# Start-up reordering in the routed MLP kernel: zero fills moved between engines, constants regrouped on GpSimd, class table built in one compare, first x transpose issued later

A Trainium2 kernel in raw Bass, reviewed for correctness before it was run.

## The reference

~~~python
import numpy as np
import jax
import jax.numpy as jnp
def _softmax(x, axis=-1):
    return jax.nn.softmax(x, axis=axis)
def _gelu(x):
    return jax.nn.gelu(x, approximate=True)
def _silu(x):
    return jax.nn.silu(x)
def _sigmoid(x):
    return jax.nn.sigmoid(x)
def _layernorm(x, axis=-1, eps=1e-05):
    m = jnp.mean(x, axis=axis, keepdims=True)
    v = jnp.var(x, axis=axis, keepdims=True)
    return (x - m) / jnp.sqrt(v + eps)
def _scatter_add(tgt, idx, src, axis=0):
    return tgt.at[idx].add(src)
def _segment_sum(src, seg, n):
    return jax.ops.segment_sum(src, seg, n)
kernel_name = 'mk_cond_seq_d1_seqx_r4_6f64ac'
def setup_inputs(seed: int=0):
    np.random.seed(seed)
    _w = jnp.asarray
    def _rec_inputs():
        import jax
        import jax.numpy as jnp
        _rk = jax.random.key(seed)
        x = -7.109e-05 + 0.9999 * jax.random.normal(jax.random.fold_in(_rk, 1), (64, 64, 256), jnp.float32)
        _lenS = 64 - jax.random.randint(jax.random.fold_in(_rk, 7), (64,), 0, max(1, 64 // 4) + 1, jnp.int32)
        _lenS2 = 64 - jax.random.randint(jax.random.fold_in(_rk, 8), (64,), 0, max(1, 64 // 4) + 1, jnp.int32)
        itok_B_0_2 = jax.random.randint(jax.random.fold_in(_rk, 11), (64,), 0, 3, jnp.int32)
        return (x, itok_B_0_2)
    x, itok_B_0_2 = _rec_inputs()
    def _L0_cond_setup():
        import jax, jax.numpy as jnp
        import numpy as np
        H = 256
        EPS = 1e-05
        def _gelu(x):
            return jax.nn.gelu(x, approximate=False)
        key = jax.random.key(seed)
        ks = jax.random.split(key, 16)
        s = 1.0 / np.sqrt(H)
        inp = {'x': jax.random.normal(ks[0], (64, 256, H), dtype=jnp.float32), 'condition': jax.random.randint(ks[1], (64,), 0, 3), 'w1_nr': jax.random.normal(ks[2], (H, H), dtype=jnp.float32) * s, 'b1_nr': jnp.zeros((H,), dtype=jnp.float32), 'w2_nr': jax.random.normal(ks[3], (H, H), dtype=jnp.float32) * s, 'b2_nr': jnp.zeros((H,), dtype=jnp.float32), 'w1_tsr': jax.random.normal(ks[4], (H, H), dtype=jnp.float32) * s, 'b1_tsr': jnp.zeros((H,), dtype=jnp.float32), 'w2_tsr': jax.random.normal(ks[5], (H, H), dtype=jnp.float32) * s, 'b2_tsr': jnp.zeros((H,), dtype=jnp.float32), 'w1_sr': jax.random.normal(ks[6], (H, 2 * H), dtype=jnp.float32) * s, 'b1_sr': jnp.zeros((2 * H,), dtype=jnp.float32), 'w2_sr': jax.random.normal(ks[7], (2 * H, H), dtype=jnp.float32) * (1.0 / np.sqrt(2 * H)), 'b2_sr': jnp.zeros((H,), dtype=jnp.float32), 'w3_sr': jax.random.normal(ks[8], (H, H), dtype=jnp.float32) * s, 'b3_sr': jnp.zeros((H,), dtype=jnp.float32), 'gamma': jnp.ones((H,), dtype=jnp.float32), 'beta': jnp.zeros((H,), dtype=jnp.float32)}
        return inp
    _L0_cond_all = _L0_cond_setup()
    _L0_cond_in = {k: v for k, v in _L0_cond_all.items() if k in ('w1_nr', 'b1_nr', 'w2_nr', 'b2_nr', 'w1_tsr', 'b1_tsr', 'w2_tsr', 'b2_tsr', 'w1_sr', 'b1_sr', 'w2_sr', 'b2_sr', 'w3_sr', 'b3_sr', 'gamma', 'beta')}
    del _L0_cond_all
    return {'x': x, 'itok_B_0_2': itok_B_0_2, 'L0_cond_w1_nr': _L0_cond_in['w1_nr'], 'L0_cond_b1_nr': _L0_cond_in['b1_nr'], 'L0_cond_w2_nr': _L0_cond_in['w2_nr'], 'L0_cond_b2_nr': _L0_cond_in['b2_nr'], 'L0_cond_w1_tsr': _L0_cond_in['w1_tsr'], 'L0_cond_b1_tsr': _L0_cond_in['b1_tsr'], 'L0_cond_w2_tsr': _L0_cond_in['w2_tsr'], 'L0_cond_b2_tsr': _L0_cond_in['b2_tsr'], 'L0_cond_w1_sr': _L0_cond_in['w1_sr'], 'L0_cond_b1_sr': _L0_cond_in['b1_sr'], 'L0_cond_w2_sr': _L0_cond_in['w2_sr'], 'L0_cond_b2_sr': _L0_cond_in['b2_sr'], 'L0_cond_w3_sr': _L0_cond_in['w3_sr'], 'L0_cond_b3_sr': _L0_cond_in['b3_sr'], 'L0_cond_gamma': _L0_cond_in['gamma'], 'L0_cond_beta': _L0_cond_in['beta']}
def reference(x, itok_B_0_2, L0_cond_w1_nr, L0_cond_b1_nr, L0_cond_w2_nr, L0_cond_b2_nr, L0_cond_w1_tsr, L0_cond_b1_tsr, L0_cond_w2_tsr, L0_cond_b2_tsr, L0_cond_w1_sr, L0_cond_b1_sr, L0_cond_w2_sr, L0_cond_b2_sr, L0_cond_w3_sr, L0_cond_b3_sr, L0_cond_gamma, L0_cond_beta):
    import jax
    import jax.numpy as jnp
    def _L0_cond_ref(x, condition, w1_nr, b1_nr, w2_nr, b2_nr, w1_tsr, b1_tsr, w2_tsr, b2_tsr, w1_sr, b1_sr, w2_sr, b2_sr, w3_sr, b3_sr, gamma, beta):
        import jax, jax.numpy as jnp
        import numpy as np
        H = 256
        EPS = 1e-05
        def _gelu(x):
            return jax.nn.gelu(x, approximate=False)
        out_nr = _gelu(jnp.einsum('bth,hk->btk', x, w1_nr) + b1_nr)
        out_nr = jnp.einsum('bth,hk->btk', out_nr, w2_nr) + b2_nr
        out_tsr = _gelu(jnp.einsum('bth,hk->btk', x, w1_tsr) + b1_tsr)
        out_tsr = jnp.einsum('bth,hk->btk', out_tsr, w2_tsr) + b2_tsr
        h = _gelu(jnp.einsum('bth,hk->btk', x, w1_sr) + b1_sr)
        h = _gelu(jnp.einsum('bth,hk->btk', h, w2_sr) + b2_sr)
        out_sr = jnp.einsum('bth,hk->btk', h, w3_sr) + b3_sr
        c = condition[:, None, None]
        out = jnp.where(c == 0, out_nr, jnp.where(c == 1, out_tsr, jnp.where(c == 2, out_sr, jnp.zeros_like(x))))
        y = x + out
        mu = jnp.mean(y, axis=-1, keepdims=True)
        var = jnp.mean((y - mu) ** 2, axis=-1, keepdims=True)
        return (y - mu) * jax.lax.rsqrt(var + EPS) * gamma + beta
    x = _L0_cond_ref(x, itok_B_0_2, L0_cond_w1_nr, L0_cond_b1_nr, L0_cond_w2_nr, L0_cond_b2_nr, L0_cond_w1_tsr, L0_cond_b1_tsr, L0_cond_w2_tsr, L0_cond_b2_tsr, L0_cond_w1_sr, L0_cond_b1_sr, L0_cond_w2_sr, L0_cond_b2_sr, L0_cond_w3_sr, L0_cond_b3_sr, L0_cond_gamma, L0_cond_beta)
    return x
_drawn_inputs = setup_inputs
def setup_inputs(seed=0):
    import zlib
    import numpy as np
    out = dict(_drawn_inputs(seed))
    spreads = {'L0_cond_b1_nr': (0.0, 0.1),
     'L0_cond_b2_nr': (0.0, 0.1),
     'L0_cond_b1_tsr': (0.0, 0.1),
     'L0_cond_b2_tsr': (0.0, 0.1),
     'L0_cond_b1_sr': (0.0, 0.414),
     'L0_cond_b2_sr': (0.0, 0.279),
     'L0_cond_b3_sr': (0.0, 0.1),
     'L0_cond_gamma': (1.0, 0.2),
     'L0_cond_beta': (0.0, 0.1)}
    factors = {}
    for name, (base, spread) in spreads.items():
        noise = np.random.default_rng([zlib.crc32(name.encode()), seed]).standard_normal(out[name].shape)
        drawn = base * np.exp(spread * noise) if base else spread * noise
        out[name] = jnp.asarray(drawn.astype(out[name].dtype))
    for name, factor in factors.items():
        out[name] = (out[name] * factor).astype(out[name].dtype)
    return out
~~~

## The kernel before

This version passed the check below.

Parts that the change does not touch are left out, as marked.

~~~python
from contextlib import ExitStack
import concourse.bass as bass
from concourse import mybir
ALU = mybir.AluOpType
ACT = mybir.ActivationFunctionType
AX = mybir.AxisListType
F32 = mybir.dt.float32
F32R = mybir.dt.float32r
I32 = mybir.dt.int32
U32 = mybir.dt.uint32
P = 128
EPS = 1e-5
NONE, SR, TSR, NR, HALF_TSR, HALF_NR, EMPTY = range(7)
ROUTES = 4
def build_cond_mlp(nc, x, cond, w1_nr, b1_nr, w2_nr, b2_nr, w1_tsr, b1_tsr, w2_tsr, b2_tsr,
                   w1_sr, b1_sr, w2_sr, b2_sr, w3_sr, b3_sr, gamma, beta, out):
    B, T, H = x.shape
    KT = H // P
    HT = w1_sr.shape[1] // P
    PER = 512 // T
    TT = PER * T // P
    ROWS = P // PER
    SLOTS = B // PER + ROUTES - 2
    GROUPS = SLOTS + 1
    MIN_GROUPS = B // PER
    NROWS = B * ROWS
    PLACES = SLOTS * PER
    POOL_TT = TT - 1
    HPER, HTT, HROWS = PER // 2, TT // 2, 2 * ROWS
    HNROWS = B * HROWS
    FAR = 1024.0
    assert KT == 2 and HT == 4 and TT * ROWS == T and TT == 4 and B % PER == 0
    with ExitStack() as ctx:
        def sb(name, shape, dt=F32):
            return ctx.enter_context(nc.sbuf_tensor(name, shape, dt))
        def sem(name):
            return ctx.enter_context(nc.semaphore(name))
# ... lines 38 to 104 left out
        zeros = sb("zeros", [1, ROUTES + 2])
        ends = sb("ends", [1, ROUTES + 2])
        ended = sb("ended", [1, GROUPS, ROUTES + 2])
        cls_f = sb("cls_f", [1, GROUPS])
        cls_tab = sb("cls_tab", [1, GROUPS], I32)
        xs = [sb(f"xs{s}", [P, TT, H]) for s in range(SLOTS)]
        xs_half = sb("xs_half", [P, HTT, H])
        x_hi = [sb(f"x_hi{p}", [P, KT, 512], F32R) for p in range(2)]
        x_lo = [sb(f"x_lo{p}", [P, KT, 512], F32R) for p in range(2)]
        h_hi = sb("h_hi", [P, HT, 512], F32R)
        h_lo = sb("h_lo", [P, HT, 512], F32R)
        f_hi = [sb(f"f_hi{p}", [P, KT, 512], F32R) for p in range(2)]
        f_lo = [sb(f"f_lo{p}", [P, KT, 512], F32R) for p in range(2)]
        stats = sb("stats", [P, TT, 6])
        neg_mean = sb("neg_mean", [P, GROUPS, TT])
        var_eps = sb("var_eps", [P, GROUPS, TT])
        rstd = sb("rstd", [P, GROUPS, TT])
        shift = sb("shift", [P, SLOTS, TT])
        def psum(name, banks):
            return ctx.enter_context(nc.psum_tensor(name, [P, banks, 512], F32))
        ps_x = psum("ps_x", KT)
        ps_a = [psum(f"ps_a{m}", 1) for m in range(2)]
        ps_b = psum("ps_b", 1)
# ... lines 128 to 130 left out
        w_in = [sem(f"w_in{i}") for i in range(7)]
        rows_in = sem("rows_in")
        bf_in = sem("bf_in")
        bias_in = sem("bias_in")
        seeded = sem("seeded")
        bcast_in = sem("bcast_in")
        consts = sem("consts")
        pool_step = sem("pool_step")
        zeroed = sem("zeroed")
        dve_step = sem("dve_step")
        own_done = sem("own_done")
        counts_ps = sem("counts_ps")
        place_done = sem("place_done")
        rows_ps = sem("rows_ps")
        load_idx_done = sem("load_idx_done")
        store_idx_done = sem("store_idx_done")
        at_place_done = sem("at_place_done")
        places_ps = sem("places_ps")
        place_tab_done = sem("place_tab_done")
# ... lines 150 to 156 left out
        w_lo_done = sem("w_lo_done")
        wf_lo_done = sem("wf_lo_done")
        ident_done = sem("ident_done")
        x_loaded = [sem(f"x_loaded{s}") for s in range(SLOTS)]
# ... lines 161 to 184 left out
        ORDER_CONSTS, CONSTS = 10, 17
        WARM = 10
        EARLY = 3
        HID = 6
        SHORT, SHORT_STEP = (4, 6), (4, 2)
# ... lines 190 to 199 left out
        W_F = [wf_part(0, SR, w3_sr), wf_part(1, TSR, w2_tsr), wf_part(2, NR, w2_nr)]
# ... lines 201 to 230 left out
        def store_half_part(eng, seq_regs, taken_regs, g, first):
# ... lines 232 to 235 left out
            for j in range(HPER // 2):
                rows = slice((first + j) * HROWS, (first + j + 1) * HROWS)
                eng.dma_start(out[bass.ds(seqs[j], 1), :, :].rearrange("a (q t) h -> (a q) t h", t=HTT),
                              xs_half[rows, :, :], cond=(taken[j] > 0)).then_inc(stored_last, 16)
        def each_step(eng, cls, step, half, finish):
            def end(s):
                with eng.If(cls[s] < EMPTY):
# ... lines 243 to 245 left out
            for s in range(SLOTS + 1):
                if s < MIN_GROUPS:
                    step(s)
                elif s < SLOTS:
                    with eng.If(cls[s] > NR):
# ... lines 251 to 257 left out
                    with eng.Else():
                        step(s)
                else:
                    with eng.If(cls[s - 1] < HALF_TSR):
# ... lines 262 to 278 left out
                    half_part(n)
                with eng.Else():
                    pass
        @block.sync
        def _(sp):
            sp.dma_start(cond_col[:, :], cond.rearrange("(b a) -> b a", a=1)).then_inc(cond_in, 16)
            for i in (0, 1):
                sp.dma_start(W_L1[i][0], W_L1[i][1]).then_inc(w_in[i], 16)
            sp.dma_start(W_F[0][0], W_F[0][1]).then_inc(w_in[4], 16)
            sp.wait_ge(zeroed, 2)
            for r, b in ((SR, b3_sr), (TSR, b2_tsr), (NR, b2_nr)):
                sp.dma_start(bf_raw[:, r * H:(r + 1) * H], b.rearrange("(a n) -> a n", a=1).broadcast_to([2, H])
                             ).then_inc(bf_in, 16)
            for dst, b in ((gamma_b, gamma), (beta_b, beta)):
                sp.dma_start(dst[:, :], b.rearrange("(a n) -> a n", a=1).broadcast_to([P, H])
                             ).then_inc(bcast_in, 16)
            sp.wait_ge(x_loaded[0], 16)
            for i in (2, 3):
                sp.dma_start(W_L1[i][0], W_L1[i][1]).then_inc(w_in[i], 16)
            for i in (1, 2):
                sp.dma_start(W_F[i][0], W_F[i][1]).then_inc(w_in[4 + i], 16)
            for r, b in ((SR, b3_sr), (TSR, b2_tsr), (NR, b2_nr)):
                sp.dma_start(bias_b[:, r * H:(r + 1) * H], b.rearrange("(a n) -> a n", a=1).broadcast_to([P, H])
                             ).then_inc(bias_in, 16)
            sp.wait_ge(tab_done, 1)
            cls = load_classes(sp, "sp_cls")
            seq_regs = [sp.alloc_register(f"sp_seq{j}") for j in range(PER // 2)]
            taken_regs = [sp.alloc_register(f"sp_taken{j}") for j in range(PER // 2)]
            def sp_finish(g):
                store_part(sp, seq_regs, taken_regs, g - 1, 0)
                for s in range(g + 1):
                    if s != g - 1:
                        sp.wait_ge(stored[s], 16)
            def sp_half(g):
                store_half_part(sp, seq_regs, taken_regs, g, 0)
                sp.sem_inc(stored_last, 16 * (PER - HPER))
                for s in range(g):
                    sp.wait_ge(stored[s], 16)
            each_step(sp, cls, lambda s: None, sp_half, sp_finish)
            sp.wait_ge(stored_last, 16 * PER)
        @block.gpsimd
        def _(pool):
            nc.gpsimd.iota(route_id[:, :], [[-1, ROUTES]], base=NR, channel_multiplier=0,
                           allow_small_or_imprecise_dtypes=True).then_inc(consts, 1)
            nc.gpsimd.memset(ones_b[:, :], 1.0).then_inc(consts, 1)
            nc.gpsimd.memset(tri[:, :], 1.0).then_inc(pool_step, 1)
            nc.gpsimd.memset(bias_rows[:, :], 0.0).then_inc(zeroed, 1)
            pool.wait_ge(pool_step, 1)
            nc.gpsimd.affine_select(out=tri[:, :], in_=tri[:, :], compare_op=ALU.is_ge, fill=0.0,
                                    base=-1, pattern=[[1, B]], channel_multiplier=-1).then_inc(consts, 1)
            for first, n, base_at in ((0, TSR, 0), (TSR, 1, HPER), (NR, ROUTES - NR, 0)):
                nc.gpsimd.iota(steps_of[:, first:first + n, :], [[0, n], [PER, PER]], base=base_at,
                               channel_multiplier=0, allow_small_or_imprecise_dtypes=True).then_inc(consts, 1)
            nc.gpsimd.iota(full[:, :], [[PER, PER]], base=PER, channel_multiplier=0,
                           allow_small_or_imprecise_dtypes=True).then_inc(consts, 1)
            nc.gpsimd.iota(slot_id[:, :], [[1, GROUPS]], base=0, channel_multiplier=0,
                           allow_small_or_imprecise_dtypes=True).then_inc(consts, 1)
            nc.gpsimd.iota(row_place[:, :], [[1, PER], [0, ROWS]], base=0, channel_multiplier=0,
                           allow_small_or_imprecise_dtypes=True).then_inc(consts, 1)
            nc.gpsimd.iota(row_val[:, :], [[0, PER], [1, ROWS]], base=-NROWS, channel_multiplier=ROWS,
                           allow_small_or_imprecise_dtypes=True).then_inc(consts, 1)
            nc.gpsimd.iota(minus_row[:, :], [[0, 1]], base=0, channel_multiplier=-1,
                           allow_small_or_imprecise_dtypes=True).then_inc(consts, 1)
            nc.gpsimd.memset(ident[:, :], 0.0).then_inc(pool_step, 1)
            pool.wait_ge(pool_step, 2)
            nc.gpsimd.affine_select(out=ident[:, :], in_=ident[:, :], compare_op=ALU.not_equal, fill=1.0,
                                    base=0, pattern=[[-1, P]], channel_multiplier=1).then_inc(consts, 1)
            nc.gpsimd.memset(bf_raw[:, NONE * H:(NONE + 1) * H], 0.0).then_inc(zeroed, 1)
            nc.gpsimd.memset(bias_b[:, NONE * H:(NONE + 1) * H], 0.0).then_inc(zeroed, 1)
            nc.gpsimd.iota(place_id[:, :], [[1, PLACES]], base=0, channel_multiplier=0,
                           allow_small_or_imprecise_dtypes=True).then_inc(consts, 1)
            nc.gpsimd.iota(seq_ones[:, 0:1], [[0, 1]], base=0, channel_multiplier=1,
                           allow_small_or_imprecise_dtypes=True).then_inc(consts, 1)
            nc.gpsimd.memset(seq_ones[:, 1:2], 1.0).then_inc(consts, 1)
            nc.gpsimd.iota(half_row_place[:, :], [[1, HPER], [0, HROWS]], base=0, channel_multiplier=0,
                           allow_small_or_imprecise_dtypes=True).then_inc(consts, 1)
            nc.gpsimd.iota(half_row_val[:, :], [[0, HPER], [1, HROWS]], base=-HNROWS, channel_multiplier=HROWS,
                           allow_small_or_imprecise_dtypes=True).then_inc(consts, 1)
            nc.gpsimd.memset(half[:, :], -0.5).then_inc(pool_step, 1)
            x_rows = x.rearrange("b (q t) h -> (b q) (t h)", t=TT)
            out_rows = out.rearrange("b (q t) h -> (b q) (t h)", t=TT)
            half_x_rows = x.rearrange("b (q t) h -> (b q) (t h)", t=HTT)
            def gather(s):
                nc.gpsimd.indirect_dma_start(
                    out=xs[s][:, :, :].rearrange("p t h -> p (t h)"), out_offset=None, in_=x_rows,
                    in_offset=bass.IndirectOffsetOnAxis(ap=load_idx[:, s:s + 1], axis=0)
                ).then_inc(x_loaded[s], 16)
            none = slice(NONE * KT * H, (NONE + 1) * KT * H)
            for w in (wf_hi, wf_lo):
                nc.gpsimd.memset(w[:, none].bitcast(F32), 0.0).then_inc(wf_lo_done, 1)
            pool.wait_ge(load_idx_done, 1)
            for s in range(EARLY):
                gather(s)
            pool.wait_ge(w_lo_done, 2)
            for i, (raw, _, hi, lo) in enumerate(W_F):
                pool.wait_ge(wf_hi_done, i + 1)
                nc.gpsimd.tensor_tensor(lo.rearrange("p k n -> p (k n)"), raw.rearrange("p k n -> p (k n)"),
                                        hi.bitcast(F32).rearrange("p k n -> p (k n)"), ALU.subtract
                                        ).then_inc(wf_lo_done, 1)
            for s in range(EARLY, SLOTS):
                gather(s)
            pool.wait_ge(half_idx_done, 1)
            nc.gpsimd.indirect_dma_start(
                out=xs_half[:, :, :].rearrange("p t h -> p (t h)"), out_offset=None, in_=half_x_rows,
                in_offset=bass.IndirectOffsetOnAxis(ap=half_load_idx[:, 0:1], axis=0)).then_inc(half_loaded, 16)
            pool.wait_ge(bcast_in, 16 * 2)
            pool.wait_ge(pool_step, 3)
            pool.wait_ge(tab_done, 1)
            cls = load_classes(pool, "pool_cls")
            last_row = pool.alloc_register("last_row")
            pool.reg_mov(last_row, NROWS - 1)
            def root(g, n=TT):
                pool.wait_ge(mv_done, g + 1)
                nc.gpsimd.tensor_tensor(rstd[:, g, 0:n], var_eps[:, g, 0:n], half[:, 0:n], ALU.pow
                                        ).then_inc(rstd_step, 1)
            def shifted(g):
                pool.wait_ge(rstd_step, g + 1)
                nc.gpsimd.tensor_tensor(shift[:, g, :], rstd[:, g, :], neg_mean[:, g, :], ALU.mult
                                        ).then_inc(rstd_done, 1)
            def times_gamma(g, n, z_count):
                tiles = xs[g][:, 0:n, :]
                pool.wait_ge(z_done, TT * g + z_count)
                nc.gpsimd.tensor_tensor(tiles, tiles, spread(gamma_b, n), ALU.mult).then_inc(gam_pool, 1)
            def plus_beta(g, n):
                tiles = xs[g][:, 0:n, :]
                pool.wait_ge(gam_pool, g + 1)
                nc.gpsimd.tensor_tensor(tiles, tiles, spread(beta_b, n), ALU.add).then_inc(o_pool, 1)
            def scatter(g, last):
                if g == 0:
                    pool.wait_ge(store_idx_done, 1)
                if not last:
                    pool.wait_ge(o_pool, g + 1)
                pool.wait_ge(o_dve, 2 * (g + 1))
                nc.gpsimd.indirect_dma_start(
                    out=out_rows, out_offset=bass.IndirectOffsetOnAxis(ap=store_idx[:, g:g + 1], axis=0),
                    in_=xs[g][:, :, :].rearrange("p t h -> p (t h)"), in_offset=None,
                    bounds_check=last_row, oob_is_err=False).then_inc(stored[g], 16)
            def pool_group(g):
# ... lines 417 to 431 left out
            def pool_half(g):
# ... lines 433 to 437 left out
                scatter(g - 1, True)
            each_step(pool, cls, pool_step_of, pool_half, pool_finish)
        @block.scalar
        def _(act):
            act.wait_ge(zeroed, 1)
            for row, b in ((4 * SR, b1_sr), (4 * TSR, b1_tsr), (4 * NR, b1_nr), (14, b2_sr)):
                n = b.shape[0] // P
                act.dma_start(bias_rows[row:row + n, :], b.rearrange("(m p) -> m p", p=P)).then_inc(rows_in, 16)
            act.wait_ge(consts, CONSTS)
            nc.scalar.activation(warm[:, :], ident[0:1, 0:1], ACT.Gelu)
            nc.scalar.activation(ident_r[:, :], ident[:, :], ACT.Copy).then_inc(ident_done, 1)
            def w_high(i):
                act.wait_ge(w_in[i], 16)
                nc.scalar.activation(W_L1[i][2], W_L1[i][0], ACT.Copy).then_inc(w_hi_done, 1)
            def wf_high(i):
                act.wait_ge(w_in[4 + i], 16)
                nc.scalar.activation(W_F[i][2], W_F[i][0], ACT.Copy).then_inc(wf_hi_done, 1)
            def other_routes():
                for i in (2, 3):
                    w_high(i)
                for i in (1, 2):
                    wf_high(i)
            def x_high(g):
                act.wait_ge(xT_ready, upto_x(g))
                nc.scalar.activation(x_hi[g % 2][:, :, :], ps_x[:, :, :], ACT.Copy).then_inc(x_hi_done, 1)
            def x_high_half(g):
                act.wait_ge(xT_ready, upto_x(g))
                nc.scalar.activation(x_hi[g % 2][:, :, 0:HTT * P], ps_x[:, :, 0:HTT * P], ACT.Copy
                                     ).then_inc(x_hi_done, 1)
            def seed(g):
                if g == 0:
                    act.wait_ge(zeroed, 3)
                    act.wait_ge(bias_in, 16 * 3)
                else:
                    act.wait_ge(y_done, g)
                b_at = act.snap(cls[g].with_bounds(max_val=NR) * H)
                nc.scalar.activation(
                    ps_f[:, :, :].rearrange("p b (t h) -> p (b t) h", t=2),
                    bias_b[:, bass.ds(b_at, H)].rearrange("p (a h) -> p a h", a=1).broadcast_to([P, TT, H]),
                    ACT.Copy).then_inc(seeded, 1)
            def gelu(bank, hi, bias, nth, count):
                act.wait_ge(mm_ready, nth)
# ... lines 480 to 495 left out
                    z(g, t, ps_z[:, 0, (t - 2) * H:(t - 1) * H])
                for t in (0, 1):
                    z(g, t, xs[g][:, t, :])
            def normed_second(g):
                act.wait_ge(rstd_done, g + 1)
                for t in range(TT):
                    z(g, t, xs[g][:, t, :] if t < 2 else ps_a[0][:, 0, (t - 2) * H:(t - 1) * H])
            seq_regs = [act.alloc_register(f"act_seq{j}") for j in range(PER // 2)]
            taken_regs = [act.alloc_register(f"act_taken{j}") for j in range(PER // 2)]
            w_high(0)
            w_high(1)
            wf_high(0)
            act.wait_ge(bf_in, 16 * 3)
            nc.scalar.activation(bf_round[:, :], bf_raw[:, :], ACT.Copy).then_inc(bf_rounded, 1)
            act.wait_ge(bias_done, 1)
            act.wait_ge(tab_done, 1)
            cls = load_classes(act, "act_cls")
            for kt in range(KT):
                act.wait_ge(xT_ready, kt + 1)
                nc.scalar.activation(x_hi[0][:, kt, :], ps_x[:, kt, :], ACT.Copy).then_inc(x_hi_done, 1)
            def act_step(s):
                f = f_hi[s % 2]
# ... lines 518 to 554 left out
                store_half_part(act, seq_regs, taken_regs, g, HPER // 2)
            each_step(act, cls, act_step, act_half, act_finish)
        @block.vector
        def _(dve):
            step = [0]
            def chain(ins):
                step[0] += 1
                ins.then_inc(dve_step, 1)
                dve.wait_ge(dve_step, step[0])
            nc.vector.memset(zeros[:, :], 0.0)
            nc.vector.memset(bf_parts[:, :].bitcast(F32), 0.0)
            nc.vector.memset(ones2[:, :].bitcast(F32), 1.0)
            nc.vector.memset(warm_x[:, :].bitcast(F32), 1.0)
            dve.wait_ge(cond_in, 16)
            chain(nc.vector.tensor_scalar(key[:, :], cond_col[:, :].bitcast(U32), float(NR), None, ALU.min))
            dve.wait_ge(consts, ORDER_CONSTS)
            nc.vector.tensor_scalar(own[:, :], route_id[:, :], key[:, 0:1], None, ALU.is_equal
                                    ).then_inc(own_done, 1)
            nc.vector.tensor_scalar(before[:, :], route_id[:, :], key[:, 0:1], None, ALU.is_gt)
            nc.vector.tensor_scalar(tsr_far[:, :], key[:, :], float(NR - TSR), FAR, ALU.is_equal, ALU.mult
                                    ).then_inc(dve_step, 1)
            step[0] += 1
            dve.wait_ge(own_done, 1)
            dve.wait_ge(counts_ps, 1)
            nc.vector.tensor_tensor(rank_of[:, :], ranks_pt, own[:, :], ALU.mult).then_inc(dve_step, 1)
            nc.vector.tensor_tensor(
                over[:, :, :], counts_pt.rearrange("b (r a) -> b r a", a=1).broadcast_to([B, ROUTES, PER]),
                steps_of[:, :, :], ALU.is_gt).then_inc(dve_step, 1)
            step[0] += 2
            dve.wait_ge(dve_step, step[0] - 1)
            nc.vector.tensor_reduce(rank[:, :], rank_of[:, :], AX.X, ALU.add).then_inc(dve_step, 1)
            dve.wait_ge(dve_step, step[0])
            nc.vector.tensor_tensor(
                over_before[:, :, :], over[:, :, :],
                before[:, :].rearrange("b (r a) -> b r a", a=1).broadcast_to([B, ROUTES, PER]), ALU.mult
            ).then_inc(dve_step, 1)
            nc.vector.tensor_scalar(past_tsr[:, :], over[:, TSR, :], 0.0, tsr_far[:, 0:1], ALU.is_equal, ALU.mult
                                    ).then_inc(dve_step, 1)
            step[0] += 3
            dve.wait_ge(dve_step, step[0] - 2)
            nc.vector.tensor_scalar(passed[:, 0, :], full[:, :], rank[:, 0:1], None, ALU.is_le).then_inc(dve_step, 1)
            dve.wait_ge(dve_step, step[0])
            nc.vector.scalar_tensor_tensor(out=passed[:, 1, :], in0=steps_of[:, 0, :], scalar=rank[:, 0:1],
                                           in1=past_tsr[:, :], op0=ALU.is_le, op1=ALU.mult).then_inc(dve_step, 1)
            nc.vector.tensor_reduce(base[:, :], over_before[:, :, :], AX.XY, ALU.add).then_inc(dve_step, 1)
            step[0] += 3
            dve.wait_ge(dve_step, step[0] - 1)
            chain(nc.vector.tensor_reduce(nth[:, :], passed[:, :, :], AX.XY, ALU.add))
            chain(nc.vector.scalar_tensor_tensor(out=in_place[:, :], in0=nth[:, :], scalar=-float(PER),
                                                 in1=rank[:, :], op0=ALU.mult, op1=ALU.add))
            nc.vector.tensor_scalar(in_slot[:, :], slot_id[:, 0:SLOTS], base[:, 0:1], nth[:, 0:1],
                                    ALU.subtract, ALU.is_equal).then_inc(place_done, 1)
            nc.vector.scalar_tensor_tensor(out=row_at[:, :], in0=row_place[:, :], scalar=in_place[:, 0:1],
                                           in1=row_val[:, :], op0=ALU.is_equal, op1=ALU.mult
                                           ).then_inc(place_done, 1)
            nc.vector.tensor_reduce(kinds[:, 0:NR], over[:, 0:NR, :], AX.X, ALU.add).then_inc(dve_step, 1)
            nc.vector.tensor_copy(cnt[:, :], counts_pt).then_inc(dve_step, 1)
            step[0] += 2
            dve.wait_ge(rows_ps, 1)
            nc.vector.tensor_scalar(load_idx[:, :], rows_pt, float(NROWS), float(NROWS - 1), ALU.add, ALU.min
                                    ).then_inc(load_idx_done, 1)
            nc.vector.tensor_scalar(store_idx[:, :], rows_pt, float(NROWS), None, ALU.add
                                    ).then_inc(store_idx_done, 1)
            dve.wait_ge(dve_step, step[0])
            chain(nc.vector.tensor_scalar(kinds[:, HALF_TSR:HALF_TSR + 1], kinds[:, TSR:TSR + 1], float(PER),
                                          cnt[:, TSR:TSR + 1], ALU.mult, ALU.is_lt))
            chain(nc.vector.tensor_scalar(nr_slack[:, :], kinds[:, HALF_TSR:HALF_TSR + 1], -float(HPER), float(HPER),
                                          ALU.mult, ALU.add))
            chain(nc.vector.tensor_scalar(over_nr[:, :], steps_of[:, 0, :], nr_slack[:, 0:1], cnt[:, NR:NR + 1],
                                          ALU.add, ALU.is_lt))
            chain(nc.vector.tensor_reduce(kinds[:, NR:NR + 1], over_nr[:, :], AX.X, ALU.add))
            chain(nc.vector.tensor_scalar(kinds[:, HALF_NR:HALF_NR + 1], kinds[:, NR:NR + 1], float(PER),
                                          cnt[:, NR:NR + 1], ALU.mult, ALU.is_lt))
            chain(nc.vector.tensor_tensor_scan(ends[:, :], kinds[0:1, :], zeros[:, :], 0.0, ALU.add, ALU.add))
            for r in range(ROUTES + 2):
                nc.vector.tensor_scalar(ended[:, :, r], slot_id[0:1, :], ends[:, r:r + 1], None, ALU.is_ge
                                        ).then_inc(dve_step, 1)
            step[0] += ROUTES + 2
            dve.wait_ge(dve_step, step[0])
            chain(nc.vector.tensor_reduce(cls_f[:, :], ended[:, :, :], AX.X, ALU.add))
            nc.vector.tensor_copy(cls_tab[:, :], cls_f[:, :]).then_inc(tab_done, 1)
            dve.wait_ge(rows_t, 1)
            nc.vector.tensor_copy(bias_cols[:, :], bias_pt).then_inc(bias_done, 1)
            def half_rows():
                dve.wait_ge(half_rows_ps, 1)
                nc.vector.tensor_scalar(half_load_idx[:, :], half_rows_pt, float(HNROWS), float(HNROWS - 1),
                                        ALU.add, ALU.min).then_inc(half_idx_done, 1)
            def w_low(i):
                dve.wait_ge(w_hi_done, i + 1)
                nc.vector.tensor_tensor(W_L1[i][3], W_L1[i][0], W_L1[i][2].bitcast(F32), ALU.subtract
# ... lines 645 to 672 left out
            def moments(g, bank, n=TT):
# ... lines 674 to 678 left out
                nc.vector.tensor_scalar(neg_mean[:, g, 0:n], mv[:, :, 0], -1.0, None, ALU.mult)
                nc.vector.tensor_scalar(var_eps[:, g, 0:n], mv[:, :, 1], EPS, None, ALU.add).then_inc(mv_done, 1)
            def gamma_beta(g, tiles, out_tiles, n, z_count):
                dve.wait_ge(z_done, TT * g + z_count)
# ... lines 683 to 735 left out
                times_gamma_first(g - 1, next_tile, TT, u_next)
                dve.wait_ge(f_ready, 2 * g + 1)
                for t in range(HTT):
                    nc.vector.bn_stats(stats[:, t, :], half_tile(t)).then_inc(bn_done, 1)
                moments(g, ps_b, HTT)
                root_and_beta(g - 1, next_tile, xs[g - 1], TT, u_next)
                dve.wait_ge(mv_done, g + 1)
                times_gamma_first(g, half_tile, HTT, u_last)
                root_and_beta(g, half_tile, xs_half, HTT, u_last)
            w_low(0)
            nc.vector.scalar_tensor_tensor(out=place[:, :], in0=base[:, :], scalar=float(PER), in1=rank[:, :],
                                           op0=ALU.mult, op1=ALU.add).then_inc(dve_step, 1)
            nc.vector.tensor_scalar(near[:, :], nth[:, :], FAR / 2, None, ALU.is_lt).then_inc(dve_step, 1)
            nc.vector.tensor_tensor(own_kind[:, :], own[:, :], kinds[:, 0:ROUTES], ALU.mult).then_inc(dve_step, 1)
            step[0] += 3
            dve.wait_ge(consts, CONSTS)
            dve.wait_ge(dve_step, step[0])
            nc.vector.tensor_scalar(at_place[:, 0:PLACES], place_id[:, :], place[:, 0:1], near[:, 0:1],
                                    ALU.is_equal, ALU.mult).then_inc(at_place_done, 1)
            chain(nc.vector.tensor_reduce(own_full[:, :], own_kind[:, :], AX.X, ALU.add))
            chain(nc.vector.scalar_tensor_tensor(out=half_place[:, :], in0=own_full[:, :], scalar=-float(PER),
                                                 in1=rank[:, :], op0=ALU.mult, op1=ALU.add))
            nc.vector.tensor_scalar(at_place[:, PLACES:PLACES + HPER], place_id[:, 0:HPER], half_place[:, 0:1], None,
                                    ALU.is_equal).then_inc(at_place_done, 1)
            nc.vector.scalar_tensor_tensor(out=half_row_at[:, :], in0=half_row_place[:, :], scalar=half_place[:, 0:1],
                                           in1=half_row_val[:, :], op0=ALU.is_equal, op1=ALU.mult
                                           ).then_inc(half_place_done, 1)
            for kt in range(KT):
                dve.wait_ge(x_hi_done, kt + 1)
                nc.vector.tensor_tensor(x_lo[0][:, kt, :], ps_x[:, kt, :], x_hi[0][:, kt, :].bitcast(F32),
                                        ALU.subtract).then_inc(x_lo_done, 1)
            w_low(1)
            dve.wait_ge(tab_done, 1)
            half_rows()
            cls = load_classes(dve, "dve_cls")
            def bias_parts():
                dve.wait_ge(bf_rounded, 1)
                nc.vector.scalar_tensor_tensor(out=bf_parts[0:2, :], in0=bf_round[:, :].bitcast(F32),
                                               scalar=minus_row[:, 0:1], in1=bf_raw[:, :], op0=ALU.mult, op1=ALU.add
                                               ).then_inc(bf_done, 1)
            def norm_part(s):
# ... lines 777 to 787 left out
            def dve_step_of(s):
# ... lines 789 to 791 left out
                with dve.If(cls[s] < TSR):
# ... lines 793 to 797 left out
                    if s == 0:
                        w_low(2)
                        w_low(3)
                with dve.Else():
                    if s == 0:
                        w_low(2)
                        w_low(3)
                    for m in range(2):
                        low(ps_a[m][:, 0, :], f[:, m, :], f_l[:, m, :], HID * s + SHORT[m], SHORT_STEP[m])
# ... lines 807 to 814 left out
        def _(pe):
            pe.wait_ge(consts, ORDER_CONSTS)
            pe.wait_ge(own_done, 1)
            nc.tensor.matmul(counts_pt, ones_b[:, :], own[:, :], start=True, stop=True)
            nc.tensor.matmul(ranks_pt, tri[:, :], own[:, :], start=True, stop=True).then_inc(counts_ps, 1)
            pe.wait_ge(place_done, 2)
            nc.tensor.matmul(rows_pt, row_at[:, :], in_slot[:, :], start=True, stop=True).then_inc(rows_ps, 1)
            pe.wait_ge(consts, CONSTS)
            pe.wait_ge(rows_in, 16 * 4)
            nc.tensor.transpose(bias_pt, bias_rows[:, :], ident[0:16, 0:16]).then_inc(rows_t, 1)
            def transpose_x(g):
                pe.wait_ge(x_loaded[g], 16)
# ... lines 827 to 881 left out
            def last_layer(g):
                if g == 0:
                    pe.wait_ge(wf_lo_done, 2 + len(W_F))
                    pe.wait_ge(bf_done, 1)
                pe.wait_ge(gelu_done, HID * g + HID)
# ... lines 887 to 953 left out
            def long_second(g):
                pe.wait_ge(w_lo_done, 2)
                for m, bank in ((0, ps_a[1]), (1, ps_b)):
                    dst = bank[:, 0, :]
                    cols = slice(m * P, (m + 1) * P)
                    pe.wait_ge(low_done, HID * g + 2 + m)
                    for kt in range(HT):
# ... lines 961 to 968 left out
                            pe.wait_ge(low_done, HID * g + kt + 1)
                        mm = nc.tensor.matmul(dst, w2_hi[:, kt, cols], h_lo[:, kt, :], start=False,
                                              stop=(kt == HT - 1))
                    mm.then_inc(mm_ready, 1)
            for i in range(WARM):
                nc.tensor.matmul(ps_f[:, i % 2, :], ones2[:, :], warm_x[:, :], start=True, stop=True)
            pe.wait_ge(bias_done, 1)
            pe.wait_ge(tab_done, 1)
            cls = load_classes(pe, "pe_cls")
            transpose_x(0)
            pe.wait_ge(at_place_done, 2)
            nc.tensor.matmul(places_pt[:, 0, :], seq_ones[:, 0:1], at_place[:, :], start=True, stop=True)
            nc.tensor.matmul(places_pt[:, 1, :], seq_ones[:, 1:2], at_place[:, :], start=True, stop=True
                             ).then_inc(places_ps, 1)
            pe.wait_ge(half_place_done, 1)
            nc.tensor.matmul(half_rows_pt, half_row_at[:, :], seq_ones[:, 1:2], start=True, stop=True
                             ).then_inc(half_rows_ps, 1)
            def pe_step(s):
                if s > 0:
                    pe.wait_ge(x_lo_done, upto_x(s))
                    if_next(pe, cls, s, transpose_x, transpose_half)
                with pe.If(cls[s] < TSR):
                    long_first(s)
                with pe.Else():
                    with pe.If(cls[s] < NR):
                        short_first(TSR, s)
                    with pe.Else():
# ... lines 996 to 1001 left out
INPUTS = ["x", "itok_B_0_2"] + ["L0_cond_" + n for n in (
    "w1_nr", "b1_nr", "w2_nr", "b2_nr", "w1_tsr", "b1_tsr", "w2_tsr", "b2_tsr",
    "w1_sr", "b1_sr", "w2_sr", "b2_sr", "w3_sr", "b3_sr", "gamma", "beta")]
def kernel(**inputs):
# ... lines 1006 to 1010 left out
    for name in INPUTS:
        a = np.ascontiguousarray(inputs[name])
        arrays[f"{name}_dram"] = a
        args.append(nc.dram_tensor(f"{name}_dram", a.shape, mybir.dt.from_np(a.dtype), kind="ExternalInput").ap())
    args.append(nc.dram_tensor("out_dram", inputs["x"].shape, F32, kind="ExternalOutput").ap())
# ... lines 1016 to 1019 left out
~~~

## The change

The change shortens the path from the condition vector to the routing tables and the first gather. GpSimd keeps to the iotas that the routing needs, and builds `ident` and the `bias_b` zeros only while it would be waiting for the Vector engine. The zero fills of `bf_raw` and of the NONE columns of `wf_hi` and `wf_lo` move to the Vector and Scalar engines. The six compares that fill `ended` become one broadcast compare. `w_low(0)` and `transpose_x(0)` step behind the small placement work.

~~~diff
--- before.py
+++ after.py
@@ -136,8 +136,9 @@
         bcast_in = sem("bcast_in")
         consts = sem("consts")
         pool_step = sem("pool_step")
         zeroed = sem("zeroed")
+        bf_zeroed = sem("bf_zeroed")
         dve_step = sem("dve_step")
         own_done = sem("own_done")
         counts_ps = sem("counts_ps")
         place_done = sem("place_done")
@@ -284,9 +285,9 @@
             sp.dma_start(cond_col[:, :], cond.rearrange("(b a) -> b a", a=1)).then_inc(cond_in, 16)
             for i in (0, 1):
                 sp.dma_start(W_L1[i][0], W_L1[i][1]).then_inc(w_in[i], 16)
             sp.dma_start(W_F[0][0], W_F[0][1]).then_inc(w_in[4], 16)
-            sp.wait_ge(zeroed, 2)
+            sp.wait_ge(bf_zeroed, 1)
             for r, b in ((SR, b3_sr), (TSR, b2_tsr), (NR, b2_nr)):
                 sp.dma_start(bf_raw[:, r * H:(r + 1) * H], b.rearrange("(a n) -> a n", a=1).broadcast_to([2, H])
                              ).then_inc(bf_in, 16)
             for dst, b in ((gamma_b, gamma), (beta_b, beta)):
@@ -338,14 +339,8 @@
             nc.gpsimd.iota(row_val[:, :], [[0, PER], [1, ROWS]], base=-NROWS, channel_multiplier=ROWS,
                            allow_small_or_imprecise_dtypes=True).then_inc(consts, 1)
             nc.gpsimd.iota(minus_row[:, :], [[0, 1]], base=0, channel_multiplier=-1,
                            allow_small_or_imprecise_dtypes=True).then_inc(consts, 1)
-            nc.gpsimd.memset(ident[:, :], 0.0).then_inc(pool_step, 1)
-            pool.wait_ge(pool_step, 2)
-            nc.gpsimd.affine_select(out=ident[:, :], in_=ident[:, :], compare_op=ALU.not_equal, fill=1.0,
-                                    base=0, pattern=[[-1, P]], channel_multiplier=1).then_inc(consts, 1)
-            nc.gpsimd.memset(bf_raw[:, NONE * H:(NONE + 1) * H], 0.0).then_inc(zeroed, 1)
-            nc.gpsimd.memset(bias_b[:, NONE * H:(NONE + 1) * H], 0.0).then_inc(zeroed, 1)
             nc.gpsimd.iota(place_id[:, :], [[1, PLACES]], base=0, channel_multiplier=0,
                            allow_small_or_imprecise_dtypes=True).then_inc(consts, 1)
             nc.gpsimd.iota(seq_ones[:, 0:1], [[0, 1]], base=0, channel_multiplier=1,
                            allow_small_or_imprecise_dtypes=True).then_inc(consts, 1)
@@ -353,20 +348,24 @@
             nc.gpsimd.iota(half_row_place[:, :], [[1, HPER], [0, HROWS]], base=0, channel_multiplier=0,
                            allow_small_or_imprecise_dtypes=True).then_inc(consts, 1)
             nc.gpsimd.iota(half_row_val[:, :], [[0, HPER], [1, HROWS]], base=-HNROWS, channel_multiplier=HROWS,
                            allow_small_or_imprecise_dtypes=True).then_inc(consts, 1)
+            pool.wait_ge(own_done, 1)
+            nc.gpsimd.memset(ident[:, :], 0.0).then_inc(pool_step, 1)
+            pool.wait_ge(pool_step, 2)
+            nc.gpsimd.affine_select(out=ident[:, :], in_=ident[:, :], compare_op=ALU.not_equal, fill=1.0,
+                                    base=0, pattern=[[-1, P]], channel_multiplier=1).then_inc(consts, 1)
             nc.gpsimd.memset(half[:, :], -0.5).then_inc(pool_step, 1)
+            pool.wait_ge(place_done, 2)
+            nc.gpsimd.memset(bias_b[:, NONE * H:(NONE + 1) * H], 0.0).then_inc(zeroed, 1)
             x_rows = x.rearrange("b (q t) h -> (b q) (t h)", t=TT)
             out_rows = out.rearrange("b (q t) h -> (b q) (t h)", t=TT)
             half_x_rows = x.rearrange("b (q t) h -> (b q) (t h)", t=HTT)
             def gather(s):
                 nc.gpsimd.indirect_dma_start(
                     out=xs[s][:, :, :].rearrange("p t h -> p (t h)"), out_offset=None, in_=x_rows,
                     in_offset=bass.IndirectOffsetOnAxis(ap=load_idx[:, s:s + 1], axis=0)
                 ).then_inc(x_loaded[s], 16)
-            none = slice(NONE * KT * H, (NONE + 1) * KT * H)
-            for w in (wf_hi, wf_lo):
-                nc.gpsimd.memset(w[:, none].bitcast(F32), 0.0).then_inc(wf_lo_done, 1)
             pool.wait_ge(load_idx_done, 1)
             for s in range(EARLY):
                 gather(s)
             pool.wait_ge(w_lo_done, 2)
@@ -445,8 +444,13 @@
                 act.dma_start(bias_rows[row:row + n, :], b.rearrange("(m p) -> m p", p=P)).then_inc(rows_in, 16)
             act.wait_ge(consts, CONSTS)
             nc.scalar.activation(warm[:, :], ident[0:1, 0:1], ACT.Gelu)
             nc.scalar.activation(ident_r[:, :], ident[:, :], ACT.Copy).then_inc(ident_done, 1)
+            def none_zero(w):
+                nc.scalar.activation(
+                    w[:, NONE * KT * H:(NONE + 1) * KT * H].rearrange("p (a n) -> p a n", n=P),
+                    ident[:, :].rearrange("p (a n) -> p a n", a=1).broadcast_to([P, KT * H // P, P]),
+                    ACT.Copy, scale=0.0).then_inc(wf_lo_done, 1)
             def w_high(i):
                 act.wait_ge(w_in[i], 16)
                 nc.scalar.activation(W_L1[i][2], W_L1[i][0], ACT.Copy).then_inc(w_hi_done, 1)
             def wf_high(i):
@@ -465,9 +469,9 @@
                 nc.scalar.activation(x_hi[g % 2][:, :, 0:HTT * P], ps_x[:, :, 0:HTT * P], ACT.Copy
                                      ).then_inc(x_hi_done, 1)
             def seed(g):
                 if g == 0:
-                    act.wait_ge(zeroed, 3)
+                    act.wait_ge(zeroed, 2)
                     act.wait_ge(bias_in, 16 * 3)
                 else:
                     act.wait_ge(y_done, g)
                 b_at = act.snap(cls[g].with_bounds(max_val=NR) * H)
@@ -501,9 +505,11 @@
                 for t in range(TT):
                     z(g, t, xs[g][:, t, :] if t < 2 else ps_a[0][:, 0, (t - 2) * H:(t - 1) * H])
             seq_regs = [act.alloc_register(f"act_seq{j}") for j in range(PER // 2)]
             taken_regs = [act.alloc_register(f"act_taken{j}") for j in range(PER // 2)]
+            none_zero(wf_hi)
             w_high(0)
+            none_zero(wf_lo)
             w_high(1)
             wf_high(0)
             act.wait_ge(bf_in, 16 * 3)
             nc.scalar.activation(bf_round[:, :], bf_raw[:, :], ACT.Copy).then_inc(bf_rounded, 1)
@@ -560,8 +566,9 @@
             def chain(ins):
                 step[0] += 1
                 ins.then_inc(dve_step, 1)
                 dve.wait_ge(dve_step, step[0])
+            nc.vector.memset(bf_raw[:, NONE * H:(NONE + 1) * H], 0.0).then_inc(bf_zeroed, 1)
             nc.vector.memset(zeros[:, :], 0.0)
             nc.vector.memset(bf_parts[:, :].bitcast(F32), 0.0)
             nc.vector.memset(ones2[:, :].bitcast(F32), 1.0)
             nc.vector.memset(warm_x[:, :].bitcast(F32), 1.0)
@@ -625,13 +632,12 @@
             chain(nc.vector.tensor_reduce(kinds[:, NR:NR + 1], over_nr[:, :], AX.X, ALU.add))
             chain(nc.vector.tensor_scalar(kinds[:, HALF_NR:HALF_NR + 1], kinds[:, NR:NR + 1], float(PER),
                                           cnt[:, NR:NR + 1], ALU.mult, ALU.is_lt))
             chain(nc.vector.tensor_tensor_scan(ends[:, :], kinds[0:1, :], zeros[:, :], 0.0, ALU.add, ALU.add))
-            for r in range(ROUTES + 2):
-                nc.vector.tensor_scalar(ended[:, :, r], slot_id[0:1, :], ends[:, r:r + 1], None, ALU.is_ge
-                                        ).then_inc(dve_step, 1)
-            step[0] += ROUTES + 2
-            dve.wait_ge(dve_step, step[0])
+            chain(nc.vector.tensor_tensor(
+                ended[:, :, :],
+                slot_id[0:1, :].rearrange("b (s r) -> b s r", r=1).broadcast_to([1, GROUPS, ROUTES + 2]),
+                ends[:, :].rearrange("b (s r) -> b s r", s=1).broadcast_to([1, GROUPS, ROUTES + 2]), ALU.is_ge))
             chain(nc.vector.tensor_reduce(cls_f[:, :], ended[:, :, :], AX.X, ALU.add))
             nc.vector.tensor_copy(cls_tab[:, :], cls_f[:, :]).then_inc(tab_done, 1)
             dve.wait_ge(rows_t, 1)
             nc.vector.tensor_copy(bias_cols[:, :], bias_pt).then_inc(bias_done, 1)
@@ -741,9 +747,8 @@
                 root_and_beta(g - 1, next_tile, xs[g - 1], TT, u_next)
                 dve.wait_ge(mv_done, g + 1)
                 times_gamma_first(g, half_tile, HTT, u_last)
                 root_and_beta(g, half_tile, xs_half, HTT, u_last)
-            w_low(0)
             nc.vector.scalar_tensor_tensor(out=place[:, :], in0=base[:, :], scalar=float(PER), in1=rank[:, :],
                                            op0=ALU.mult, op1=ALU.add).then_inc(dve_step, 1)
             nc.vector.tensor_scalar(near[:, :], nth[:, :], FAR / 2, None, ALU.is_lt).then_inc(dve_step, 1)
             nc.vector.tensor_tensor(own_kind[:, :], own[:, :], kinds[:, 0:ROUTES], ALU.mult).then_inc(dve_step, 1)
@@ -759,8 +764,9 @@
                                     ALU.is_equal).then_inc(at_place_done, 1)
             nc.vector.scalar_tensor_tensor(out=half_row_at[:, :], in0=half_row_place[:, :], scalar=half_place[:, 0:1],
                                            in1=half_row_val[:, :], op0=ALU.is_equal, op1=ALU.mult
                                            ).then_inc(half_place_done, 1)
+            w_low(0)
             for kt in range(KT):
                 dve.wait_ge(x_hi_done, kt + 1)
                 nc.vector.tensor_tensor(x_lo[0][:, kt, :], ps_x[:, kt, :], x_hi[0][:, kt, :].bitcast(F32),
                                         ALU.subtract).then_inc(x_lo_done, 1)
@@ -974,16 +980,16 @@
                 nc.tensor.matmul(ps_f[:, i % 2, :], ones2[:, :], warm_x[:, :], start=True, stop=True)
             pe.wait_ge(bias_done, 1)
             pe.wait_ge(tab_done, 1)
             cls = load_classes(pe, "pe_cls")
-            transpose_x(0)
             pe.wait_ge(at_place_done, 2)
             nc.tensor.matmul(places_pt[:, 0, :], seq_ones[:, 0:1], at_place[:, :], start=True, stop=True)
             nc.tensor.matmul(places_pt[:, 1, :], seq_ones[:, 1:2], at_place[:, :], start=True, stop=True
                              ).then_inc(places_ps, 1)
             pe.wait_ge(half_place_done, 1)
             nc.tensor.matmul(half_rows_pt, half_row_at[:, :], seq_ones[:, 1:2], start=True, stop=True
                              ).then_inc(half_rows_ps, 1)
+            transpose_x(0)
             def pe_step(s):
                 if s > 0:
                     pe.wait_ge(x_lo_done, upto_x(s))
                     if_next(pe, cls, s, transpose_x, transpose_half)
~~~

## The check

The check is the build for the chip, then a run in the instruction-level simulator with its race detector on. The run must end, and the outputs must be finite and agree with the reference within bounds. The ways it can end:

A. it passes
B. a data race: two accesses to the same memory (SBUF, PSUM or DRAM) that nothing orders, a PSUM bank conflict among them
C. a semaphore race: a wait that different increments can meet, or an increment or clear that is not ordered with a wait and can change what the wait sees
D. deadlock or hang: instructions wait on each other for ever, whether the build finds the cycle, the simulator stops, or the run times out
E. NaN or inf turns up in an output or on the way
F. wrong values: finite, but they differ from the reference by more than the check allows
G. a read of memory that was never written or still holds another tile's data, or an access out of bounds
H. the build refuses the kernel: no space, an operand or instruction that the hardware rules do not allow, or a check of the builder such as low-precision accumulation
I. the chip stops the program with an error

## The review, before the run

**Constants on GpSimd.** The first ten `consts` increments are unchanged: `route_id`, `ones_b`, `tri`, three `steps_of`, `full`, `slot_id`, `row_place`, `row_val`. `ORDER_CONSTS = 10` therefore still covers what the ordering code reads. After them come `minus_row` 11, `place_id` 12, `seq_ones` 13 and 14, `half_row_place` 15, `half_row_val` 16 and `ident` 17. The total is still `CONSTS = 17`, and the readers of those tensors in view follow a wait for 17. `pool_step` keeps its order: `tri`, `ident`, `half`.

**New waits on GpSimd, for a cycle.** `pool.wait_ge(own_done, 1)` needs the Vector engine past `consts >= 10`, all issued earlier. `pool.wait_ge(place_done, 2)` needs `counts_ps`. PE produces that after only `consts >= 10` and `own_done`. Neither chain needs `ident`, so there is no cycle.

**`zeroed` and `bf_zeroed`.** `zeroed` now counts `bias_rows` then `bias_b`, both on GpSimd in order. `act.wait_ge(zeroed, 1)` still means `bias_rows`, and `seed` waits for 2, the new total. `bf_raw`'s NONE columns are cleared on Vector. SP waits `bf_zeroed` before its `bf_raw` DMAs, and ACT reads the whole tensor after `bf_in` 48, so the fill is ordered through SP. The `bias_b` DMAs write other columns.

**`wf_lo_done` has two producers.** ACT adds 2 through `none_zero`, and GpSimd adds 3 in the `W_F` loop. The visible reader waits for `2 + len(W_F)`, which is 5 and the whole total. No subset can meet that wait, so mixed order is harmless.

**`none_zero`.** Each NONE range is `KT * H = 512` columns, viewed as 4 × 128. `ident` is broadcast to `[P, 4, P]`, so the shapes match. `scale=0.0` on finite 0/1 data gives zero, and the output tensor is float32r. ACT has waited for `consts` 17, so `ident` is complete. GpSimd writes other columns.

**Class table.** `slot_id` is viewed as `[1, 11, 1]` and `ends` as `[1, 1, 6]`, both broadcast to `[1, 11, 6]`. `slot_id >= ends` keeps the operand order of the old `tensor_scalar`. `chain` adds one to `step` and waits, which replaces the six increments consistently.

**`w_low(0)` moved.** It still precedes `w_low(1)`, so `w_lo_done` counts in the same order. `place`, `near` and `own_kind` do not depend on it. `at_place_done` and `half_place_done` now come before its wait on `w_hi_done`.

**`transpose_x(0)` moved: the place of least trust.** PE now waits for `at_place_done` 2 and `half_place_done` 1 before transposing. The Vector engine raises both without needing `x_hi_done`, so no loop forms: placement, PE, transposes, `x_hi`, `x_lo`, `w_low(1)`, then GpSimd's `w_lo_done` wait. GpSimd has issued `gather(0)` before that wait.

The PSUM homes of `places_pt` and `half_rows_pt` are not in view. They cannot sensibly share `ps_x`. The passing version wrote them after the x transposes, while ACT and Vector could be reading `ps_x`. The order of the warm matmuls before the placement matmuls is unchanged, so the written-bits in `ps_f` are as before. `half_rows()` still follows `x_lo` and `w_low(1)` on Vector, and later PE writes are unchanged.

**Uninitialised reads.** All NONE columns are still written before their readers. `seq_ones` is covered by PE's earlier wait for `consts` 17. `half` is still filled before the first gather.

The remaining doubt is an unseen wait on `zeroed` 3, a partial wait on `wf_lo_done`, or a bank shared out of sight.

A 91%, B 3%, C 1%, D 2%, E 0.5%, F 1%, G 0.5%, H 1%, I 0%.

Forecast: A.

## The result

The version passed the check. It also gave the right result on a Trainium2 chip.

## An earlier try

An earlier version of this change failed with a semaphore race:

~~~text
SemaphoreRace: Activation (I-796) waits for semaphore $115 zeroed >= 1, which can be met by DVE (I-2160) (incremented it to 1) and also by Pool (I-515) (incremented it to 2): on hardware the wait may pass after either.
~~~

From that version to this one:

~~~diff
--- before.py
+++ after.py
@@ -131,18 +131,19 @@
         w_in = [sem(f"w_in{i}") for i in range(7)]
         rows_in = sem("rows_in")
         bf_in = sem("bf_in")
         bias_in = sem("bias_in")
         seeded = sem("seeded")
         bcast_in = sem("bcast_in")
         consts = sem("consts")
         pool_step = sem("pool_step")
         zeroed = sem("zeroed")
+        bf_zeroed = sem("bf_zeroed")
         dve_step = sem("dve_step")
         own_done = sem("own_done")
         counts_ps = sem("counts_ps")
         place_done = sem("place_done")
         rows_ps = sem("rows_ps")
         load_idx_done = sem("load_idx_done")
         store_idx_done = sem("store_idx_done")
         at_place_done = sem("at_place_done")
         places_ps = sem("places_ps")
@@ -279,19 +280,19 @@
                     half_part(n)
                 with eng.Else():
                     pass
         @block.sync
         def _(sp):
             sp.dma_start(cond_col[:, :], cond.rearrange("(b a) -> b a", a=1)).then_inc(cond_in, 16)
             for i in (0, 1):
                 sp.dma_start(W_L1[i][0], W_L1[i][1]).then_inc(w_in[i], 16)
             sp.dma_start(W_F[0][0], W_F[0][1]).then_inc(w_in[4], 16)
-            sp.wait_ge(zeroed, 2)
+            sp.wait_ge(bf_zeroed, 1)
             for r, b in ((SR, b3_sr), (TSR, b2_tsr), (NR, b2_nr)):
                 sp.dma_start(bf_raw[:, r * H:(r + 1) * H], b.rearrange("(a n) -> a n", a=1).broadcast_to([2, H])
                              ).then_inc(bf_in, 16)
             for dst, b in ((gamma_b, gamma), (beta_b, beta)):
                 sp.dma_start(dst[:, :], b.rearrange("(a n) -> a n", a=1).broadcast_to([P, H])
                              ).then_inc(bcast_in, 16)
             sp.wait_ge(x_loaded[0], 16)
             for i in (2, 3):
                 sp.dma_start(W_L1[i][0], W_L1[i][1]).then_inc(w_in[i], 16)
@@ -463,19 +464,19 @@
             def x_high(g):
                 act.wait_ge(xT_ready, upto_x(g))
                 nc.scalar.activation(x_hi[g % 2][:, :, :], ps_x[:, :, :], ACT.Copy).then_inc(x_hi_done, 1)
             def x_high_half(g):
                 act.wait_ge(xT_ready, upto_x(g))
                 nc.scalar.activation(x_hi[g % 2][:, :, 0:HTT * P], ps_x[:, :, 0:HTT * P], ACT.Copy
                                      ).then_inc(x_hi_done, 1)
             def seed(g):
                 if g == 0:
-                    act.wait_ge(zeroed, 3)
+                    act.wait_ge(zeroed, 2)
                     act.wait_ge(bias_in, 16 * 3)
                 else:
                     act.wait_ge(y_done, g)
                 b_at = act.snap(cls[g].with_bounds(max_val=NR) * H)
                 nc.scalar.activation(
                     ps_f[:, :, :].rearrange("p b (t h) -> p (b t) h", t=2),
                     bias_b[:, bass.ds(b_at, H)].rearrange("p (a h) -> p a h", a=1).broadcast_to([P, TT, H]),
                     ACT.Copy).then_inc(seeded, 1)
             def gelu(bank, hi, bias, nth, count):
@@ -560,19 +561,19 @@
                 store_half_part(act, seq_regs, taken_regs, g, HPER // 2)
             each_step(act, cls, act_step, act_half, act_finish)
         @block.vector
         def _(dve):
             step = [0]
             def chain(ins):
                 step[0] += 1
                 ins.then_inc(dve_step, 1)
                 dve.wait_ge(dve_step, step[0])
-            nc.vector.memset(bf_raw[:, NONE * H:(NONE + 1) * H], 0.0).then_inc(zeroed, 1)
+            nc.vector.memset(bf_raw[:, NONE * H:(NONE + 1) * H], 0.0).then_inc(bf_zeroed, 1)
             nc.vector.memset(zeros[:, :], 0.0)
             nc.vector.memset(bf_parts[:, :].bitcast(F32), 0.0)
             nc.vector.memset(ones2[:, :].bitcast(F32), 1.0)
             nc.vector.memset(warm_x[:, :].bitcast(F32), 1.0)
             dve.wait_ge(cond_in, 16)
             chain(nc.vector.tensor_scalar(key[:, :], cond_col[:, :].bitcast(U32), float(NR), None, ALU.min))
             dve.wait_ge(consts, ORDER_CONSTS)
             nc.vector.tensor_scalar(own[:, :], route_id[:, :], key[:, 0:1], None, ALU.is_equal
                                     ).then_inc(own_done, 1)
~~~

## Which parts matter

Each of these was run through the same check:

- the change without its part at lines 342 to 358 (from `nc.gpsimd.memset(ident[:, :], 0.0).then_inc(pool_step, 1)`) of the kernel before: failed with a data race ("RaceCondition: Single-core race (core 0) / WRITE(bf_raw) without proper synchronization with prior op WRITE(bf_raw) which is DVE instruction #1, but this WRITE is only synchronized with DVE instructions through #0. / Prior Instruction I-2159 : DVE Memset out=[dt.float32@bf_raw_set:[[1024, 2], [1, 256]]] mode=Const constant=0  update:S[bf_zeroed]++1")

## Why

**`zeroed`, decided by the earlier try.** In that version the Vector memset of `bf_raw` also raised `zeroed`. ACT's `act.wait_ge(zeroed, 1)` stands for the `bias_rows` memset on GpSimd, because ACT then loads rows into `bias_rows`. The tool reported that Vector or Pool could meet that wait. If Vector met it, the loads could start before GpSimd had cleared `bias_rows`.

In the present version only GpSimd raises `zeroed`: first for `bias_rows`, then for `bias_b`. A value of 1 can therefore mean only the first. `seed` waits for 2, which is now the total. A wait left at 3 would never be met (not run).

**`bf_raw`, decided by the run with a part left out.** `NONE` is 0, so the cleared columns are 0 to 255; the three loads fill the SR, TSR and NR ranges. The order for the reader is `bf_zeroed`, then `sp.wait_ge(bf_zeroed, 1)`, then the loads, then `act.wait_ge(bf_in, 16 * 3)`, then the `bf_round` activation.

With the edit at lines 342 to 358 left out, GpSimd kept its own memset of those columns beside Vector's. The detector reported two unordered writes of `bf_raw`. The message does not name the second writer, but GpSimd's memset is the only other printed write to those columns. Both write zero, and the check still refuses it. Moving the fill therefore needs the old fill removed, or ordered against the new one, as well as the new one added.

**`wf_lo_done`.** This semaphore now has two producers: ACT adds 2 through `none_zero`, and GpSimd adds 3 in the `W_F` loop. The printed reader is `pe.wait_ge(wf_lo_done, 2 + len(W_F))`, which is 5. That is every increment, so no subset can meet it. This is the difference from `zeroed` in the earlier try. The printed code also orders the two producers: each GpSimd increment waits on `wf_hi_done`, which ACT first raises in `wf_high(0)`, after both `none_zero` calls.

**`ident`.** Its `affine_select` is now the seventeenth increment of `consts`, and all seventeen come from GpSimd in order. ACT waits `act.wait_ge(consts, CONSTS)` before `none_zero` reads `ident`, so `scale=0.0` multiplies only 0 and 1. An earlier read could meet memory that was never written (not run).

**The new GpSimd waits.** `own_done` needs Vector past `consts >= 10`, and those ten increments stand earlier in GpSimd's code. `place_done` also needs `counts_ps`, which PE raises after `ORDER_CONSTS` and `own_done`. None of this needs `ident`. Had Vector waited for `CONSTS` before it raised `own_done`, GpSimd and Vector would have been waiting on each other (not run).

**`transpose_x(0)` and `w_low(0)`.** PE now waits for `at_place_done` and `half_place_done` before the transposes. On Vector both are raised before `w_low(0)` and before the `x_lo` loop that waits on `x_hi_done`. The dependence runs placement, transposes, `x_hi`, `x_lo`, and does not close.

**Class table.** The broadcast compare keeps `slot_id` as the left operand of `is_ge`, over the same 11 × 6 table. `chain` adds one to `step` for its one increment, where the old code added six for six.

**Not settled.** No run shows whether the other parts are needed or what time the change saves. That the left-out lines hold no further wait on these semaphores that breaks is known only from the pass.

## On a chip

A chip run is shown, and it gave the right result. It does not by itself prove the ordering: the tool message of the earlier try says only that such a wait may pass after either increment on hardware. The safety here rests on the code, where `zeroed` has one producer and the printed `wf_lo_done` wait takes the full total; nothing shown gives the time gained.

## The review in hindsight

The forecast was right. What decided it was counting producers per semaphore. The review found that "`zeroed` now counts `bias_rows` then `bias_b`, both on GpSimd in order". For `wf_lo_done` it found two producers, but a wait for the whole total: "No subset can meet that wait". The earlier try failed on this very point.

It also traced `bf_raw` from the Vector memset through SP to ACT, the buffer in which the run with a part left out found a race. The place it trusted least, the moved `transpose_x(0)`, held. Its argument that the placement outputs do not share `ps_x` came from the order in the version that had passed, and it listed a bank shared out of sight as a remaining doubt. No real flaw stands out.

## What to carry to other kernels

When a write moves to another engine, its semaphore increment moves too: check every wait on that semaphore for a partial count that the new producer could meet. A semaphore of its own for the moved write, as with `bf_zeroed`, or a wait for the full total of all producers, answers that one question; still trace the order from the write to each reader, and check that the new or larger waits close no cycle. Check too that the old write is gone or ordered, because two unordered writes of the same value are still reported as a race.
